# A change to a kernel

A Trainium2 kernel in Tile. Each change is traced through the code before it is run; then its result is given, and at the end why.

## The inputs

From the reference program:

~~~python
kernel_name = 'mk_cond_resid_d1_seqx_r2_26c2ff'
_drawn_inputs = setup_inputs
def setup_inputs(seed: int=0):
    np.random.seed(seed)
    _w = jnp.asarray
    def _rec_inputs():
        import jax
        import jax.numpy as jnp
        _rk = jax.random.key(seed)
        x = -0.000125 + 0.9999 * jax.random.normal(jax.random.fold_in(_rk, 1), (32, 512, 512), jnp.float32)
        _lenS = 512 - jax.random.randint(jax.random.fold_in(_rk, 7), (32,), 0, max(1, 512 // 4) + 1, jnp.int32)
        _lenS2 = 512 - jax.random.randint(jax.random.fold_in(_rk, 8), (32,), 0, max(1, 512 // 4) + 1, jnp.int32)
        cond_1024 = -0.00493535 + 1.00056 * jax.random.normal(jax.random.fold_in(_rk, 11), (32, 512), jnp.float32)
        return (x, cond_1024)
    x, cond_1024 = _rec_inputs()
    def _L0_cond_setup():
        import jax, jax.numpy as jnp
        import numpy as np
        import math
        N, T, D, H = (64, 256, 512, 512)
        def lstm_forward(x, h0, Wx, Wh, b):
            Hd = h0.shape[1]
            xW = jnp.einsum('ntd,dg->ntg', x, Wx) + b
            c0 = jnp.zeros_like(h0)
            def step(carry, xw_t):
                prev_h, prev_c = carry
                a = xw_t + prev_h @ Wh
                i = jax.nn.sigmoid(a[:, :Hd])
                f = jax.nn.sigmoid(a[:, Hd:2 * Hd])
                o = jax.nn.sigmoid(a[:, 2 * Hd:3 * Hd])
                g = jnp.tanh(a[:, 3 * Hd:])
                next_c = f * prev_c + i * g
                next_h = o * jnp.tanh(next_c)
                return ((next_h, next_c), next_h)
            (_, _), hs = jax.lax.scan(step, (h0, c0), jnp.swapaxes(xW, 0, 1))
            return jnp.swapaxes(hs, 0, 1)
        key = jax.random.key(seed)
        k1, k2, k3, k4 = jax.random.split(key, 4)
        x = jax.random.normal(k1, (N, T, D), dtype=jnp.float32)
        h0 = jax.random.normal(k2, (N, H), dtype=jnp.float32)
        Wx = jax.random.normal(k3, (D, 4 * H), dtype=jnp.float32) / math.sqrt(D)
        Wh = jax.random.normal(k4, (H, 4 * H), dtype=jnp.float32) / math.sqrt(H)
        b = jnp.zeros((4 * H,), dtype=jnp.float32)
        return {'x': x, 'h0': h0, 'Wx': Wx, 'Wh': Wh, 'b': b}
    _L0_cond_all = _L0_cond_setup()
    _L0_cond_in = {k: v for k, v in _L0_cond_all.items() if k in ('Wx', 'Wh', 'b')}
    del _L0_cond_all
    return {'x': x, 'cond_1024': cond_1024, 'L0_cond_Wx': _L0_cond_in['Wx'], 'L0_cond_Wh': _L0_cond_in['Wh'], 'L0_cond_b': _L0_cond_in['b']}
def setup_inputs(seed=0):
    import zlib
    import numpy as np
    out = dict(_drawn_inputs(seed))
    spreads = {'L0_cond_b': (0.0, 0.1)}
    factors = {}
    for name, (base, spread) in spreads.items():
        noise = np.random.default_rng([zlib.crc32(name.encode()), seed]).standard_normal(out[name].shape)
        drawn = base * np.exp(spread * noise) if base else spread * noise
        out[name] = jnp.asarray(drawn.astype(out[name].dtype))
    for name, factor in factors.items():
        out[name] = (out[name] * factor).astype(out[name].dtype)
    return out
~~~

## The kernel

This version passes the check below. Parts that the changes do not touch are left out, as marked.

~~~python
from bisect import insort
from contextlib import ExitStack
from itertools import count as count_from
import concourse.bass as bass
import concourse.tile as tile
from concourse import mybir
from concourse._compat import with_exitstack
F32 = mybir.dt.float32
AF = mybir.ActivationFunctionType
PSUM = bass.MemoryType.PSUM
DRAM = bass.MemoryType.DRAM
P = 128
B = 32
T = 512
NJ = 4
G = 4
IFG = 3 * P
ROW = 8
NROWS = T // ROW
C = 256
MO = 4
A_OPS = [('add', 2, 3), ('add', 1, 8), ('add', 0, 9), ('add', 6, 7), ('sub', 11, 0), ('sub', 6, 4), ('sub', 13, 2), ('sub', 12, 1), ('add', 1, 3), ('add', 13, 16), ('add', 5, 8), ('add', 3, 5), ('add', 4, 18), ('sub', 6, 0), ('sub', 4, 11), ('add', 5, 22), ('add', 19, 21), ('sub', 7, 19)]
A_OF = [0, 8, 0, 1, 9, 10, 11, 1, 12, 14, 15, 17, 16, 5, 13, 18, 2, 19, 20, 4, 21, 22, 23, 24, 25, 7]
B_OF = [[(2, 1), (3, 1)], [(6, 1)], [(3, 1), (0, -1)], [(4, 1), (6, 1)], [(0, 1), (6, 1)], [(0, 1)], [(1, 1), (3, 1)], [(4, 1), (7, -1)], [(1, 1), (3, 1), (4, 1), (6, 1), (5, -1), (7, -1)], [(3, 1), (0, -1)], [(4, 1), (6, 1), (5, -1), (7, -1)], [(0, 1), (7, -1)], [(4, 1), (0, -1)], [(5, 1)], [(3, 1), (7, -1)], [(1, 1), (6, 1), (2, -1)], [(2, 1), (6, -1)], [(1, 1), (6, 1), (2, -1), (5, -1)], [(2, 1), (1, -1)], [(1, 1)], [(0, 1), (2, 1), (5, 1), (7, 1), (1, -1), (3, -1), (4, -1), (6, -1)], [(1, 1), (3, 1), (7, -1)], [(7, 1)], [(1, 1), (4, 1), (6, 1), (2, -1), (5, -1), (7, -1)], [(4, 1), (7, -1)], [(5, 1), (7, 1), (1, -1), (3, -1)]]
C_OPS = [('sub', 4, 1), ('sub', 26, 3), ('sub', 26, 5), ('sub', 2, 28), ('sub', 3, 28), ('sub', 0, 29), ('sub', 29, 7), ('sub', 6, 32), ('add', 3, 32), ('sub', 33, 8), ('add', 8, 0), ('sub', 9, 27), ('add', 35, 10), ('sub', 11, 7), ('add', 37, 39), ('add', 27, 12), ('add', 39, 12), ('sub', 14, 40), ('sub', 13, 15), ('sub', 1, 15), ('sub', 16, 44), ('add', 1, 16), ('sub', 46, 17), ('sub', 45, 18), ('add', 13, 19), ('sub', 19, 49), ('sub', 20, 2), ('sub', 52, 42), ('sub', 21, 19), ('add', 6, 54), ('add', 14, 55), ('add', 14, 54), ('add', 53, 22), ('add', 55, 22), ('sub', 23, 17), ('add', 56, 60), ('add', 58, 61), ('add', 24, 61), ('add', 52, 63), ('sub', 63, 36), ('sub', 25, 57), ('sub', 25, 65)]
C_OF = [30, 38, 31, 34, 41, 48, 47, 43, 62, 50, 51, 59, 64, 66, 67, 56]
R = len(A_OF)
PAIR_A_OPS = [('add', 0, 1), ('add', 2, 3), ('add', 0, 3), ('sub', 1, 3), ('sub', 2, 0), ('sub', 5, 0), ('sub', 1, 9)]
PAIR_A_OF = [4, 5, 0, 1, 0, 3, 6, 7, 8, 8, 9, 3, 5, 10]
PAIR_B = [22, 5, 19, 13, 14, 12, 11, 24, 2, 16, 26, 17, 18, 1]
PAIR_C_OPS = [('add', 2, 3), ('add', 0, 4), ('add', 1, 4), ('add', 1, 5), ('add', 0, 5), ('add', 18, 6), ('sub', 16, 6), ('add', 19, 7), ('add', 20, 8), ('add', 2, 10), ('add', 23, 9), ('sub', 24, 11), ('add', 23, 12), ('add', 24, 12), ('add', 26, 13)]
PAIR_C_OF = [21, 14, 28, 15, 17, 25, 27, 22]
B_OF.append([(1, 1), (6, 1), (2, -1)])
PER = ROW * MO
HEAD = 6 * ROW
TAIL = 2 * ROW
NSB = (T - HEAD - TAIL) // PER
END = HEAD + NSB * PER
assert END + TAIL == T
LEAD = 25
NODES = 10
FIXED = 160
ROOM = 4300
FIRST_SUMS = 1200
BETWEEN = 1300
HEAD_ROOM = 5000
FILL_ROOM = 3000
HALF_ROOM = 2000
SPACING = 5
LATE_ORDER = (1, 0, 2, 3, (0, (0, 1)), (0, (2, 3)))
COPIED = (23, 24, 25)
SLACK = [2, 2, 2, 8]
PAIR_SLACK = [2, 6]
AHEAD = 5
RAW_FIRST = 4
def rows_by_use():
    found = []
    def visit(v):
        if v < 2 * MO:
            found.append(v // 2)
        else:
            visit(A_OPS[v - 2 * MO][1])
            visit(A_OPS[v - 2 * MO][2])
    for v in A_OF:
        visit(v)
    return list(dict.fromkeys(found))
ROWS_AT = rows_by_use()
PAIR_ROW = 2
UNITS = (
# ... lines 70 to 74 left out
EARLY = 2
RESIDENT = (0, 1, 5)
B_AT = [B_OF.index(b) for b in B_OF]
B_OPS = [
# ... lines 79 to 119 left out
def check_sums():
    value = {b: {b: 1} for b in range(8)}
    for op in B_OPS:
        if isinstance(op, int):
            continue
        n, how, a, b = op
        total = dict(value[a])
        for block, sign in value[b].items():
            total[block] = total.get(block, 0) + (sign if how == "add" else -sign)
        value[8 + n] = {block: sign for block, sign in total.items() if sign}
    for n, terms in enumerate(B_OF):
        assert len(terms) == 1 or value[8 + B_AT[n]] == dict(terms)
check_sums()
PAIR_AT = len(UNITS)
PAIRS = len(PAIR_A_OF)
SECOND_AT = PAIR_AT + PAIRS
OFF = 16
START_STEP = HEAD - LEAD
START = START_STEP + OFF
UNIT_AT = list(range(len(UNITS)))
def second_begin(n):
    return n + n * (START - SECOND_AT - PAIRS) // PAIRS
def begin(n):
    half, at = divmod(n, R // 2)
    return PER // 2 * half + at + (at >= 5) + (at >= 9)
def streamed(n):
    return len(B_OF[n]) > 1 or B_OF[n][0][0] not in RESIDENT
LAST = START + PER * (NSB - 1) + begin(R - 1)
HALVES = LAST + 3 - OFF
LOAD_AT = (2, 14, 15)
WH_AT = {k: 2 + k for k in range(NJ)}
KEPT_AT = (11, 4, 12)
XW_AT = 11
MADE_AHEAD, ON_POOL = 3, 5
MAKES_AT = {2: (1, 2), 9: (0, 1), 10: (2, PAIRS - RAW_FIRST - 1)}
LATE_ROW = END // ROW
LATE_END = END + ROW + 4
LATE_AT = [LAST + 2 + SPACING * u for u in range(NJ + 2)]
LATE_PLAN = (
# ... lines 159 to 164 left out
FILL_FROM, FILL_TO = LAST + 4, T - 3 + OFF
# ... lines 166 to 171 left out
        for _, a, b in a_ops:
# ... lines 173 to 175 left out
        for _, a, b in c_ops:
# ... lines 177 to 180 left out
        for i, (_, a, b) in enumerate(c_ops):
# ... lines 182 to 197 left out
        def done_at(n):
            return begin(n) + 4
# ... lines 200 to 208 left out
class Run:
    def __init__(self, scheme, at, row):
        self.scheme, self.at, self.row = scheme, at, row
CYCLE = Scheme(
    MO, A_OPS, A_OF, list(range(R)), C_OPS, C_OF, begin, lambda n: n % (R // 2) in (4, 8, 12), COPIED, SLACK
)
FIRST_PAIR, SECOND_PAIR = (
# ... lines 216 to 218 left out
RUNS = [Run(FIRST_PAIR, PAIR_AT, PAIR_ROW), Run(SECOND_PAIR, SECOND_AT, PAIR_ROW + 2)] + [
    Run(CYCLE, START + PER * sb, HEAD // ROW + MO * sb) for sb in range(NSB)
]
AT_FIRST = ((4, (4,)), (3, (2, 3)), (2, (7,)), (0, (1,)), (1, (6,)), (0, (5,)))
IN_STEPS = ((4, (4,)), (2, (7,)), (0, (1,)), (1, (6,)), (0, (5,)), (1, (5,)), (3, (2, 3)))
# ... lines 224 to 235 left out
):
    nc = tc.nc
    const = ctx.enter_context(tc.tile_pool(name="const", bufs=1))
    xpool = ctx.enter_context(tc.tile_pool(name="xpool", bufs=7))
    spool = ctx.enter_context(tc.tile_pool(name="spool", bufs=4))
    rpool = ctx.enter_context(tc.tile_pool(name="rpool", bufs=1))
    upool = ctx.enter_context(tc.tile_pool(name="upool", bufs=1))
    opool = ctx.enter_context(tc.tile_pool(name="opool", bufs=2))
    work = ctx.enter_context(tc.tile_pool(name="work", bufs=1))
    dram = ctx.enter_context(tc.tile_pool(name="dram", bufs=1, space=DRAM))
    psum = ctx.enter_context(tc.tile_pool(name="psum", bufs=1, space=PSUM))
    gates = [psum.tile([P, G * P], F32, name=f"gates_{i}") for i in range(2)]
    accs = [psum.tile([P, 2, C], F32, name=f"acc_{i}") for i in range(2)]
    p5 = psum.tile([P, 2, C], F32, name="p5")
    pps = [psum.tile([P, 2, C], F32, name=f"pp_{i}") for i in range(3)]
    bias_t = const.tile([P, G * NJ], F32, name="bias_t")
    bias_sb = const.tile([P, G * P], F32, name="bias_sb")
    h_init = const.tile([P, NJ, B], F32, name="h_init")
    wh_sb = const.tile([P, NJ, NJ, 2 * C], F32, name="wh_sb")
    raw_sb = const.tile([P, 8, 4, C], F32, name="raw_sb")
    raw = [raw_sb[:, i] for i in range(8)]
    tt_sb = const.tile([P, 8, 4, C], F32, name="tt_sb")
    tt_ = [tt_sb[:, i] for i in range(8)]
    rows, xw, stored = {}, {}, {}
    def load_row(i, a=0, b=ROW, queue=nc.sync):
        if i not in rows:
            rows[i] = xpool.tile([P, ROW, NJ, B], F32, name=f"row_{i}", tag="row")
        queue.dma_start(
            out=rows[i][:, a:b].rearrange("p t q b -> p (t q b)"),
            in_=x[i][:, a * P : b * P],
        )
    xr = {}
    def load_residual(t):
        m = xr[t] = xr[t + 1] = opool.tile([P, 2, NJ, B], F32, name=f"xr_{t}", tag="xr")
        i, a = divmod(t, ROW)
        nc.sync.dma_start(
            out=m.rearrange("p t q b -> p (t q b)"),
            in_=x[i][:, a * P : (a + 2) * P],
        )
    load_row(0, 0, 4, nc.scalar)
    load_row(0, 4, 8, nc.scalar)
    c_init = work.tile([P, P], F32, name="c_init", tag="c", bufs=2)
# ... lines 278 to 290 left out
    def load_wh(k):
        nc.sync.dma_start(out=wh_sb[:, k].rearrange("p j c -> p (j c)"), in_=wh[:, k])
    def t_pair(j):
        w, t = raw_sb[:, j::NJ], tt_sb[:, j::NJ]
        return [
            lambda: nc.vector.tensor_sub(t[:, :, 0::3], w[:, :, 1::2], w[:, :, 0:2]),
            lambda: nc.vector.tensor_sub(t[:, :, 1], w[:, :, 3], t[:, :, 0]),
            lambda: nc.vector.tensor_sub(t[:, :, 2], w[:, :, 2], t[:, :, 1]),
        ]
    def t_sums(i):
        w, t = raw[i], tt_[i]
        return [
            lambda: nc.vector.tensor_sub(t[:, 0::3], w[:, 1::2], w[:, 0:2]),
            lambda: nc.vector.tensor_sub(t[:, 1], w[:, 3], t[:, 0]),
            lambda: nc.vector.tensor_sub(t[:, 2], w[:, 2], t[:, 1]),
        ]
    def raw_factor(i, s):
        return raw[i][:, {1: 0, 2: 2, 3: 3}[s]] if s in (1, 2, 3) else tt_[i][:, {4: 2, 5: 0, 6: 1, 7: 3}[s]]
    PLACE = {1: (0, 0), 5: (0, 1), 6: (0, 2), 4: (1, 0), 7: (1, 1), 2: (1, 2), 3: (1, 3)}
    kept = {
        n: (
            dram.tile([P, 3 * C], F32, name=f"keep_a_{n}"),
            dram.tile([P, 4 * C], F32, name=f"keep_b_{n}"),
# ... lines 314 to 317 left out
    def keep(n, parts):
        a, b = kept[n]
        if len(parts) == 2:
            nc.sync.dma_start(out=a, in_=parts[0].rearrange("p n c -> p (n c)"))
            nc.sync.dma_start(out=b, in_=parts[1].rearrange("p n c -> p (n c)"))
            return
        a, b = (t.rearrange("p (n c) -> p n c", c=C) for t in kept[n])
        for to, part in zip((a[:, 0:1], a[:, 1:3], b[:, 0:2], b[:, 2:4]), parts):
            nc.sync.dma_start(out=to, in_=part)
    def parts_of(i):
        return raw[i][:, 0:1], tt_[i][:, 0:2], tt_[i][:, 2:4], raw[i][:, 2:4]
    def ring(n, name):
        return (
            rpool.tile([P, 3, C], F32, name=f"wa_{name}", tag="wa", bufs=3),
            rpool.tile([P, 4, C], F32, name=f"wb_{name}", tag="wb", bufs=4),
        )
    def views(t):
        a, b = t
        return (a[:, 0:1], a[:, 1:3]) + ((b[:, 0:2], b[:, 2:4]) if b is not None else ())
    def sources(u):
        return parts_of(u) if isinstance(u, int) else views(u)
    def combine(engine, to, how, a, b, parts):
        for part in parts:
            fn = engine.tensor_add if how == "add" else engine.tensor_sub
            fn(sources(to)[part], sources(a)[part], sources(b)[part])
    state = {}
    A_PART, B_PART, WHOLE = (0, 1), (2, 3), (0, 1, 2, 3)
    scratch = []
    def scratch_tile(i):
        return xpool.tile([P, ROW, NJ, B], F32, name=f"scratch_{i}", tag="row").rearrange("p t q b -> p (t q b)")
    def scratch_set(a, b):
        return a.rearrange("p (n c) -> p n c", c=C)[:, 0:3], b.rearrange("p (n c) -> p n c", c=C)
    late, stored_sums, waiting = [], set(), []
    def keep_now(n, t):
        keep(n, sources(t) if isinstance(t, int) else t)
        stored_sums.update((n, half) for half in range(2))
    def make_now(engine, t, how, a, b, n=None):
        combine(engine, t, how, a, b, WHOLE)
        if n is not None:
            keep_now(n, t)
    def make_soon(at, t, how, a, b, n):
        push(
            at + 2,
            7 * C + 3 * FIXED,
            lambda: make_now(nc.vector, t, how, a, b, n),
            lambda _: state["window"] >= at,
        )
    pair_factors = {}
    def make_for_pair(m, n, how, a, b):
        job = jobs[PAIR_AT + RAW_FIRST + m]
        assert n == B_AT[PAIR_B[RAW_FIRST + m]]
        def go():
            job.ring = pair_factors[n] = [rpool.tile([P, 3, C], F32, name=f"wa_make_{n}", tag="wa", bufs=3), None]
            combine(nc.gpsimd if m < ON_POOL else nc.vector, job.ring, how, a(), b(), A_PART)
            waiting.append((0 if m >= MADE_AHEAD else KEPT_AT[m], n, job.ring, 0))
        def rest():
            job.ring[1] = rpool.tile([P, 4, C], F32, name=f"wb_make_{n}", tag="wb", bufs=4)
            combine(nc.gpsimd, job.ring, how, a(), b(), B_PART)
            waiting.append((0 if m >= MADE_AHEAD else KEPT_AT[m], n, job.ring, 1))
        if m < MADE_AHEAD:
            go()
            rest()
        elif m < ON_POOL:
            job.first, job.rest = go, rest
        else:
            job.rest = rest
            push(
                job.w - 0.5,
                3 * C + FIXED,
                go,
                lambda _: state["window"] >= job.w - 1 and len(pair_factors) == m,
            )
    def one(u):
        return lambda: u
    def made_for(n):
        return lambda: pair_factors[n]
    PAIR_MAKES = (
        (14, "sub", one(3), one(7)),
        (12, "sub", one(4), one(0)),
        (11, "sub", one(0), one(7)),
        (7, "sub", one(4), one(7)),
        (2, "sub", one(3), one(0)),
        (16, "sub", one(2), one(6)),
        (15, "sub", one(1), made_for(16)),
        (17, "sub", made_for(15), one(5)),
        (18, "sub", one(2), one(1)),
    )
    def head(v):
        for entry in [entry for entry in waiting if entry[0] <= v]:
            waiting.remove(entry)
            _, n, t, half = entry
            nc.sync.dma_start(out=kept[n][half], in_=t[half].rearrange("p n c -> p (n c)"))
            stored_sums.add((n, half))
        pool = nc.gpsimd
        state["window"] = v
        if v == 2:
            rows[PAIR_ROW + 2] = xpool.tile([P, ROW, NJ, B], F32, name=f"row_{PAIR_ROW + 2}", tag="row")
            unit_free.append(rows[PAIR_ROW + 2].rearrange("p (h t) q b -> p h (t q b)", h=2))
            scratch.extend(ring(None, name) for name in ("early_0", "early_1"))
        if v == 4:
            tiles = [scratch_tile(i) for i in range(2)]
            extra.append(tiles[0].rearrange("p (h c) -> p h c", h=2))
            late.append(tiles[1])
            scratch.append(scratch_set(tiles[1], tiles[0]))
            make_now(pool, scratch[2], "add", 4, 6)
            make_now(pool, scratch[1], "sub", scratch[2], 5)
            make_soon(4, scratch[0], "add", 1, 3, 6)
            make_soon(6, scratch[2], "sub", scratch[0], 7, 21)
            make_soon(7, scratch[0], "add", scratch[0], scratch[1], 8)
            make_soon(8, scratch[2], "sub", 5, scratch[2], 25)
        if v == 5:
            keep_now(3, scratch[2])
            make_now(pool, scratch[1], "sub", scratch[1], 7)
        if v == 6:
            keep_now(10, scratch[1])
        if v == 9:
            make_now(pool, scratch[1], "sub", scratch[1], 2)
            make_now(pool, scratch[1], "add", scratch[1], 1)
        if v == 10:
            keep_now(23, scratch[1])
        if v in MAKES_AT:
            lo, hi = MAKES_AT[v]
            for m in range(lo, hi):
                make_for_pair(m, *PAIR_MAKES[m])
        if v == PAIR_AT + 4:
            pair_free.extend(
                spool.tile([P, 2, 2 * C], F32, name=f"slot_h{i}", tag="sums", bufs=2) for i in range(2)
            )
        if v == PAIR_AT + 5:
            pair_free.extend(t for t in unit_free if any(t is u for u in spare + pair_slots))
            pair_free.append(extra[0])
        if v == SECOND_AT - 2:
            scratch[:] = [scratch_set(late[0], scratch_tile(2))]
            make_now(pool, scratch[0], "add", 0, 6, 4)
        if v == SECOND_AT:
            make_now(pool, scratch[0], "add", 2, 3, 0)
        if v == SECOND_AT + 2:
            for t, k in zip(scratch[0], kept[23]):
                nc.sync.dma_start(out=t.rearrange("p n c -> p (n c)"), in_=k)
        if v == SECOND_AT + 3:
            make_now(pool, scratch[0], "sub", 0, scratch[0])
        if v == SECOND_AT + 1:
            keep_now(22, 7)
        if v == SECOND_AT + 2:
            keep_now(1, 6)
        if v == SECOND_AT + 4:
            make_now(pool, scratch[0], "sub", scratch[0], 3, 20)
            free.extend(as_slot(t[4]) for t in (raw, tt_))
        if v == SECOND_AT + 5:
            free.extend(as_slot(t[7]) for t in (raw, tt_))
        if v == SECOND_AT + 6:
            free.extend(as_slot(t[i]) for i in (2, 3, 6) for t in (raw, tt_))
        if v == SECOND_AT + 8:
            assert len(pair_free) == 6
            pair_free[:] = [t for t in pair_free if t is not extra[0]]
            for t in pair_free:
                if any(t is u for u in pair_slots):
                    node_free.extend(pair[:, e] for pair, u in zip(node_pairs[3:], pair_slots) if u is t for e in range(2))
                else:
                    free.append(t)
            pair_free.clear()
    def inner_sums(a, s):
        v = nc.vector
        return [s[:, g] for g in range(4)], [
            lambda: v.tensor_add(s[:, 0], a(1, 0), a(1, 1)),
            lambda: v.tensor_sub(s[:, 1], s[:, 0], a(0, 0)),
            lambda: v.tensor_sub(s[:, 2], a(0, 0), a(1, 0)),
            lambda: v.tensor_sub(s[:, 3], a(0, 1), s[:, 1]),
        ]
    def block(src):
        return lambda g, e: src[:, 4 * g : 4 * g + 4, e]
    def raw_block(i, k):
        return rows[i][:, :, 2 * k : 2 * k + 2]
    due, order = [], count_from(0)
    def push(window, columns, fn, ready):
        insort(due, (window, next(order), columns, fn, ready))
    def run_due(v, room):
# ... lines 495 to 507 left out
    node_pairs = [const.tile([P, 2, ROW, 2, B], F32, name=f"nodes_{i}") for i in range(NODES // 2)]
    node_free = [pair[:, e] for pair in node_pairs[:3] for e in range(2)]
    def node(sb, v):
        if v < 2 * sb.scheme.mo:
            return raw_block(sb.row + v // 2, v % 2)
        return nodes[sb, v]
    def node_done(sb, v):
        if v < 2 * sb.scheme.mo:
            return
        node_uses[sb, v] -= 1
        if node_uses[sb, v] == 0:
            node_free.append(nodes.pop((sb, v)))
    def push_sums(job, sb, n):
        mo, a_ops, a_of = sb.scheme.mo, sb.scheme.a_ops, sb.scheme.a_of
        def want(v):
# ... lines 523 to 527 left out
            node_uses[sb, v] = sb.scheme.node_uses[v]
            def make():
                dst = nodes[sb, v] = node_free.pop(0)
                fn = nc.vector.tensor_add if how == "add" else nc.vector.tensor_sub
                fn(dst, node(sb, a), node(sb, b))
                node_done(sb, a)
                node_done(sb, b)
# ... lines 535 to 542 left out
        def push_sum(i, fn):
            def go():
                s[i] = spool.tile([P, 4, B], F32, name=f"s{i}_{sb.at}_{n}", tag=f"s{i}", bufs=(4, 6, 4, 4)[i])
                fn(nc.vector, block(node(sb, a_of[n])))
            push(
                job.w + i,
                P,
                go,
                lambda v: v + 1 >= job.w + i
                and (a_of[n] < 2 * mo or (sb, a_of[n]) in nodes)
                and (i % 2 == 0 or s[i // 2] is not None),
            )
# ... lines 555 to 558 left out
    def left(a, s, sums):
        if s in (1, 2, 4):
            return a(*{1: (0, 0), 2: (0, 1), 4: (1, 1)}[s])
        return sums[{5: 0, 6: 1, 7: 2, 3: 3}[s]]
    jobs = {}
    count = 0
    def new_job(w, late5=False):
        nonlocal count
        job = Job()
        job.w, job.w5 = w, w + late5
        job.acc = accs[w % 2][:, w // 2 % 2]
        job.pp = pps[2 * count % 3], pps[(2 * count + 1) % 3]
        count += 1
        jobs[w] = job
        return job
    def product(job, s, part=None):
        early = job.w < EARLY
        first = gates[job.w].rearrange("p (n c) -> p n c", c=C) if early else job.pp[0]
# ... lines 577 to 598 left out
        for late, ss in AT_FIRST if v < OFF else IN_STEPS:
# ... lines 600 to 607 left out
        for late, parts in enumerate(LATE_PLAN):
# ... lines 609 to 615 left out
        job = jobs.get(v - 1)
        if job and job.w >= EARLY:
            copy_first(job)
        for job in (jobs.get(v - 1), jobs.get(v - 2)):
# ... lines 620 to 625 left out
    def evacuate_at_first(v):
        finish_halves(v)
        second_sum(v)
        third_sum(v)
        job = jobs.get(v - 1)
        if job and job.w >= EARLY:
            copy_first(job)
            copy_fifth(job)
    def finish_halves(v):
        taken = 0
        for half, late in ((1, 5), (0, 4)):
            job = jobs.get(v - late)
            if job:
                taken += job.finish(half)
        return taken
    def second_sum(v):
        job = jobs.get(v - 2)
        if not job or job.w < EARLY:
            return 0
        nc.vector.tensor_add(job.pu[:, 1], job.acc, job.p5)
        return C + FIXED
    def third_sum(v):
        job = jobs.get(v - 3)
        if not job:
            return 0
        if job.w >= EARLY:
            nc.scalar.copy(job.pp[0], job.pu)
        nc.scalar.copy(job.pp[1][:, 0], job.acc)
        nc.vector.tensor_add(job.pp[1][:, 1], job.acc, job.p5)
        return C + FIXED
    def copy_first(job):
        job.pu = upool.tile([P, 2, C], F32, name=f"pu_{job.w}", tag="pu", bufs=4)
        nc.scalar.copy(job.pu[:, 0], job.acc)
    def copy_fifth(job):
        job.p5 = upool.tile([P, C], F32, name=f"p5_{job.w}", tag="p5", bufs=4)
        nc.scalar.copy(job.p5, p5[:, job.w if job.w < EARLY else 0])
    spare = [const.tile([P, 2, 2 * C], F32, name="slot")]
    free = []
# ... lines 664 to 666 left out
    for run in RUNS:
        run.pool = pair_free if run.scheme is FIRST_PAIR else free
    def as_slot(t):
        return t.rearrange("p (h n) c -> p h (n c)", h=2)
    def store(i, j, f):
        if i not in stored:
            stored[i] = dram.tile([ROW, P, 2 * C], F32, name=f"xw_{i}", tag="xw", bufs=8)
        to = stored[i].rearrange("(g t) p c -> t p g c", g=2)
        for t in range(4):
            nc.sync.dma_start(out=to[t, j * B : (j + 1) * B], in_=f[t * B : (t + 1) * B])
    def store_half(i, h, js, f):
        if i not in stored:
            stored[i] = dram.tile([ROW, P, 2 * C], F32, name=f"xw_{i}", tag="xw", bufs=8)
        to = stored[i].rearrange("(u g t) p c -> u t p g c", u=2, g=2)
        for at, j in enumerate(js):
            for t in range(2):
                lo = (2 * at + t) * B
                nc.sync.dma_start(out=to[h, t, j * B : (j + 1) * B], in_=f[lo : lo + B])
    def half_block(src, h):
        return lambda g, e: src[:, 4 * h + 2 * g : 4 * h + 2 * g + 2, e]
    def half_factors(i, h, js, made):
        return lambda s: [
            (left(half_block(raw_block(i, k), h), s, made[k]), [raw_factor(NJ * k + j, s) for j in js])
            for k in range(2)
        ]
    def finish_unit(job, i, j, pool=unit_free):
        def finish(half):
            if half == 0:
                job.f = pool.pop(0)
# ... lines 696 to 709 left out
    def last_use(sb, v):
        c = sb.scheme
        return [u for u in (c.c_ops[v - c.r][1:] if v >= c.r else ()) if left_uses.get((sb, u)) == 1 and u not in c.c_of]
    def slot(sb, v):
        ends = last_use(sb, v)
        if ends:
            sums[sb, v] = sums[sb, ends[0]]
            moved.add((sb, ends[0]))
        else:
            sums[sb, v] = sb.pool.pop(0)
        left_uses[sb, v] = sb.scheme.uses[v]
    def used(sb, v):
        if (sb, v) in left_uses:
            left_uses[sb, v] -= 1
            if left_uses[sb, v] == 0:
                f = sums.pop((sb, v))
                if (sb, v) not in moved:
                    sb.pool.append(f)
    def put_out(sb, v):
        for at, u in enumerate(sb.scheme.c_of):
            if u == v:
                i, j = divmod(at, NJ)
                store(sb.row + i, j, sums[sb, v])
                used(sb, v)
    def add(c, v):
        return nc.vector.tensor_add if c.c_ops[v - c.r][0] == "add" else nc.vector.tensor_sub
    def finish_late(job, i, j):
        finish = finish_unit(job, i, j, free)
        def both(half):
            return finish(0) + finish(1) if half else 0
        return both
    def finish_product(job, sb, n):
        c = sb.scheme
        def finish(half):
            pp = job.pp[half].rearrange("p n c -> p (n c)")
            if n in c.copied:
# ... lines 746 to 748 left out
            def source(v):
                return pp if v == n else sums[sb, v][:, half]
# ... lines 751 to 764 left out
            for v in c.by_ready[n]:
                if v in c.at_half:
                    put_out(sb, v)
                    continue
                def go(v=v):
                    _, a, b = c.c_ops[v - c.r]
                    slot(sb, v)
                    add(c, v)(sums[sb, v], sums[sb, a], sums[sb, b])
                    used(sb, a)
                    used(sb, b)
                    put_out(sb, v)
# ... lines 776 to 784 left out
    def flat(bank):
        return bank if len(bank.shape) == 2 else bank.rearrange("p n c -> p (n c)")
    def direct(t, bank, qs=range(4), cols=slice(0, 2 * C)):
        i, a = divmod(t, ROW)
        for q in qs:
# ... lines 790 to 799 left out
    def keep_direct(t, bank, room):
        xw[t] = room
        nc.vector.tensor_add(xw[t], flat(bank), bias_sb)
# ... lines 803 to 806 left out
    def tail_room():
        if not node_free:
            f = free.pop(0)
            node_free.extend(f[:, e].rearrange("p (t e b) -> p t e b", t=ROW, e=2) for e in range(2))
        return node_free.pop(0).rearrange("p t e b -> p (t e b)")
# ... lines 812 to 825 left out
    def fill_bias(t):
        xw[t] = upool.tile([P, G * P], F32, name=f"xw_{t}", tag="xw", bufs=4)
        nc.scalar.copy(xw[t], bias_sb)
    def load_xw(t):
        i, a = divmod(t, ROW)
        nc.gpsimd.dma_start(out=xw[t], in_=stored[i][a], accum_op=mybir.AluOpType.add)
    halves = gates[HALVES % 2], gates[(HALVES + 1) % 2]
    HP = P // 2
    def half(a, m):
        return a.rearrange("p (g u) -> p g u", u=P)[:, :, m * HP : (m + 1) * HP]
    def bank_half(m):
        return halves[m][:, 0 : G * HP].rearrange("p (g u) -> p g u", u=HP)
    def seed_half(t, m):
        if t < T:
            nc.scalar.copy(bank_half(m), half(xw[t], m))
    def seed_first(t):
        if t == HALVES:
            seed_half(t, 0)
        elif t < HALVES:
            nc.scalar.copy(gates[t % 2][:, 0:IFG], xw[t][:, 0:IFG])
    def seed_last(t):
        if t == HALVES:
            seed_half(t, 1)
        elif t < HALVES:
            nc.scalar.copy(gates[(t + 1) % 2][:, IFG:], xw[t][:, IFG:])
    state.update(c=c_init, ht=h_init)
    ig = work.tile([P, P], F32, name="ig")
    def h_part(t):
        for g, cols in ((gates[t % 2], slice(0, IFG)), (gates[(t + 1) % 2], slice(IFG, G * P))):
            for k in range(NJ):
                for j in range(NJ):
                    nc.tensor.matmul(
                        g[j * B : (j + 1) * B, cols],
                        state["ht"][:, k, :],
                        wh_sb[:, k, j, cols],
                        start=False,
                        stop=True,
                        skip_group_check=True,
                    )
# ... lines 865 to 877 left out
    def x_last():
        state["x"] = work.tile([P, P], F32, name="x_last")
        nc.vector.transpose(state["x"], xr[T - 1][:, 1].rearrange("p q b -> p (q b)"))
    def cell(t):
        n, tt = divmod(t, ROW)
        s = work.tile([P, G, P], F32, name=f"s_{t}", tag="s")
        fc = work.tile([P, P], F32, name=f"fc_{t}", tag="fc")
        c = work.tile([P, P], F32, name=f"c_{t}", tag="c", bufs=2)
        tc_t, h = ig, fc
        ht = work.tile([P, NJ, B], F32, name=f"ht_{t}", tag="ht", bufs=3)
# ... lines 888 to 900 left out
    def cell_halves(t):
        n, tt = divmod(t, ROW)
        s = work.tile([P, G, P], F32, name=f"s_{t}", tag="s")
        fc = work.tile([P, P], F32, name=f"fc_{t}", tag="fc")
        c = work.tile([P, P], F32, name=f"c_{t}", tag="c", bufs=2)
        ht = work.tile([P, NJ, B], F32, name=f"ht_{t}", tag="ht", bufs=3) if t < T - 1 else None
        us = [slice(m * HP, (m + 1) * HP) for m in range(2)]
        def gates_of(m):
            g, u = bank_half(m), us[m]
            nc.scalar.activation(s[:, 0:2, u], g[:, 0:2], AF.Sigmoid)
            nc.scalar.activation(s[:, 2, u], g[:, 2], AF.Tanh)
            nc.scalar.activation(s[:, 3, u], g[:, 3], AF.Sigmoid)
        def sums_of(m):
            u = us[m]
            nc.vector.tensor_mul(fc[:, u], s[:, 1, u], state["c"][:, u])
            nc.vector.tensor_mul(ig[:, u], s[:, 0, u], s[:, 2, u])
            nc.vector.tensor_add(c[:, u], fc[:, u], ig[:, u])
        def end_of(m):
            u = us[m]
            nc.vector.tensor_mul(fc[:, u], s[:, 3, u], ig[:, u])
            if t == T - 1:
                nc.vector.tensor_add(ig[:, u], fc[:, u], state["x"][:, u])
            else:
                nc.vector.transpose(ht[:, 2 * m : 2 * m + 2].rearrange("p q b -> p (q b)"), fc[:, u])
# ... lines 925 to 944 left out
    def put_step(t):
        n, tt = divmod(t, ROW)
        ht = state["ht"]
        if tt % 2 == 0:
            state["oc"] = opool.tile([P, 2, NJ, B], F32, name=f"oc_{t}", tag="oc")
        (nc.gpsimd if t < T - 3 else nc.vector).tensor_add(state["oc"][:, tt % 2], xr[t][:, tt % 2], ht)
        if tt % 2 == 1 or t == T - 2:
            m = tt % 2 + 1
            nc.sync.dma_start(
                out=out[n][:, (tt + 1 - m) * P : (tt + 1) * P],
                in_=state["oc"][:, 0:m].rearrange("p t q b -> p (t q b)"),
            )
    for u, (i, j) in zip(UNIT_AT, UNITS):
        job = new_job(u)
        job.kind = (i, j)
# ... lines 960 to 964 left out
        job = new_job(w, True)
        job.kind = (None, j)
        job.acc, job.pp = jobs[LATE_AT[0]].acc, jobs[LATE_AT[0]].pp
    head_sums = {}
    def prepare(v):
        job = jobs.get(v)
        ops = []
        if job is None or job.w >= PAIR_AT:
            return ops
        i, j = job.kind
        x = lambda g, e: rows[i][:, 4 * g : 4 * g + 4, e::2]
        if i not in head_sums:
            both = spool.tile([P, 4, 4, 2, B], F32, name=f"s_h{i}", tag="sums", bufs=2)
            head_sums[i], ops = inner_sums(x, both)
        job.factors = lambda s: [
            (left(x, s, head_sums[i])[:, :, k], raw_factor(NJ * k + j, s)) for k in range(2)
        ]
        job.finish = finish_unit(job, i, j)
        job.release = lambda: None
        return ops
    later = [w for w in sorted(jobs) if w >= PAIR_AT]
    def announce(v):
        while later and later[0] <= v + AHEAD:
            job = jobs[later.pop(0)]
            describe(job, *job.kind)
    def describe_half(job, h, js):
        row = LATE_ROW + 1
        if not late_half:
            def begin():
                f = free.pop(0).rearrange("p k (g t b) -> p k g t b", g=8, t=2)
                for k in range(2):
                    made, more = inner_sums(half_block(raw_block(row, k), h), f[:, k, 0:4])
                    late_half.append(made)
                    half_ops.extend(more)
                half_ops.pop(0)()
# ... lines 1000 to 1006 left out
        job.factors = lambda s: half_factors(row, h, js, late_half)(s)
        job.finish = finish_late(job, row, (h, js))
    late_half, half_ops = [], []
    def describe_late(job, j):
        def make(i):
            def begin():
                if not late_pairs:
                    assert len(node_free) == NODES
                    node_free.clear()
                    late_pairs.extend(node_pairs)
                tt_[i] = late_pairs.pop(0).rearrange("p m t e b -> p (m t e b)").rearrange("p (n c) -> p n c", c=C)
                ops.extend(t_sums(i))
                ops.pop(0)()
            ops = []
            late_made[i] = []
            for m, columns in enumerate((2 * C, C, C)):
                def go(m=m):
                    (begin if m == 0 else ops.pop(0))()
                    late_made[i].append(m)
                push(
                    job.w - 2 + 0.75 * m,
                    columns,
                    go,
                    lambda v, m=m: v >= LAST + 4 and len(late_made[i]) == m,
                )
# ... lines 1032 to 1038 left out
            def both():
                f = free.pop(0).rearrange("p k (g t b) -> p k g t b", g=4, t=4)
                for k in range(2):
                    head_sums[LATE_ROW, k], more = inner_sums(block(raw_block(LATE_ROW, k)), f[:, k])
                    late_ops.extend(more)
                late_ops.pop(0)()
# ... lines 1045 to 1051 left out
        job.factors = lambda s: [
            (left(block(raw_block(LATE_ROW, k)), s, head_sums[LATE_ROW, k]), raw_factor(NJ * k + j, s)) for k in range(2)
        ]
        job.finish = finish_late(job, LATE_ROW, j)
    late_ops, late_made, late_pairs = [], {}, []
    def describe(job, sb, n):
        if sb is None:
            describe_late(job, n)
            return
        factor = B_AT[sb.scheme.b_of[n]]
        job.factor, job.kept = factor, kept.get(factor)
        if sb.scheme is FIRST_PAIR or sb.scheme is SECOND_PAIR and n == 0:
            job.kept = None
        if job.kept is None and n >= RAW_FIRST and sb.scheme is FIRST_PAIR and n < PAIRS - 1:
            right = lambda s: job.ring[PLACE[s][0]][:, PLACE[s][1]]
        elif job.kept is None:
            right = lambda s: raw_factor(B_OF[factor][0][0], s)
        else:
            right = lambda s: job.ring[PLACE[s][0]][:, PLACE[s][1]]
        left_of = sb.scheme.a_of[n]
        job.factors = lambda q: [(left(block(node(sb, left_of)), q, job.sums), right(q))]
        job.finish = finish_product(job, sb, n)
        job.release = lambda: node_done(sb, left_of)
        push_sums(job, sb, n)
    again = [i for i in range(8) if i not in RESIDENT][1::2]
    def fetch(v):
        job = jobs.get(v + 2)
        if job and LATE_AT[0] > job.w >= PAIR_AT and job.kept:
            assert {(job.factor, 0), (job.factor, 1)} <= stored_sums, (v, job.factor)
            job.ring = [rpool.tile([P, 3, C], F32, name=f"wa_{job.w}", tag="wa", bufs=3), None]
            nc.sync.dma_start(out=job.ring[0].rearrange("p n c -> p (n c)"), in_=job.kept[0])
        job = jobs.get(v)
        if job and LATE_AT[0] > job.w >= PAIR_AT and job.kept:
            job.ring[1] = rpool.tile([P, 4, C], F32, name=f"wb_{job.w}", tag="wb", bufs=4)
            nc.sync.dma_start(out=job.ring[1].rearrange("p n c -> p (n c)"), in_=job.kept[1])
        following = jobs.get(v + 1)
        if following and hasattr(following, "first"):
            following.first()
        if job and hasattr(job, "rest"):
            job.rest()
        if v in (LAST - 4, LAST - 2):
            load_row(END // ROW + (v - LAST + 4) // 2)
        for i in [i for i in range(8) if i not in RESIDENT][2 * (v - LAST) - 2 : 2 * (v - LAST)] if v > LAST else ():
            if i in again:
                f = free.pop(0)
                raw[i] = f.rearrange("p h (n c) -> p (h n) c", c=C)
            else:
                raw[i] = rpool.tile([P, 4, C], F32, name=f"raw_again_{i}", tag="wb", bufs=4)
            nc.sync.dma_start(out=raw[i].rearrange("p n c -> p (n c)"), in_=wx[i])
        sb, rest = divmod(v + 8 - START, PER)
        for k, at in WH_AT.items():
            if v == at:
                load_wh(k)
        if v in LOAD_AT:
            load_row(3 + LOAD_AT.index(v))
        if rest < MO and 0 <= sb < NSB:
            load_row(HEAD // ROW + MO * sb + ROWS_AT[rest])
    with tc.manual_schedule():
        warm = work.tile([P, G, P], F32, name="warm", tag="s")
# ... lines 1111 to 1122 left out
        first, second = jobs[0], jobs[1]
# ... lines 1124 to 1179 left out
        for k in range(T):
            if k % 2 == 0 and k + 2 < T:
                load_residual(k + 2)
            (h_part if k < HALVES else h_halves)(k)
            v = k + OFF
            if v < START:
                head(v)
            announce(v)
            for op in prepare(v):
                op()
            room = HEAD_ROOM if v < START - 4 else ROOM if k < HALVES - 1 else HALF_ROOM
            run_due(v, room - evacuate(v, room))
            products(v)
# ... lines 1193 to 1204 left out
_INS = ["x", "cond_1024", "L0_cond_Wx", "L0_cond_Wh", "L0_cond_b"]
# ... lines 1206 to 1221 left out
def kernel(**inputs):
# ... lines 1223 to 1228 left out
    arrays, args = {}, []
    for name in _INS:
        a = _laid_out(name, _np.asarray(inputs[name]))
        arrays[f"in_{name}_dram"] = a
        args.append(nc.dram_tensor(f"in_{name}_dram", a.shape, _mybir.dt.from_np(a.dtype), kind="ExternalInput").ap())
    args.append(nc.dram_tensor("out_0_dram", (NROWS, P, ROW * P), F32, kind="ExternalOutput").ap())
# ... lines 1235 to 1244 left out
~~~

## The check

Each version is built for the chip and then run in the instruction-level simulator with its race detector on. The run must end, and the outputs must be finite and agree with the reference within bounds. A version can fail by a data race, a semaphore race, a deadlock, NaN or inf, wrong values, a read of memory that it has not written, or a refusal by the build. The simulator fills memory that was never written with NaN and refuses most reads of bytes that still belong to an earlier tile. Tile gives a tile its slot at its first write; tiles of one tag take their slots in the order in which the code first writes them, while other ready work may be reordered; a deadlock over slots is found when the kernel is built.

## Change 1, to the kernel above

~~~diff
--- before.py
+++ after.py
@@ -148,10 +148,38 @@
 HALVES = LAST + 3 - OFF
 LOAD_AT = (2, 14, 15)
 WH_AT = {k: 2 + k for k in range(NJ)}
-KEPT_AT = (11, 4, 12)
+EARLY_SUMS = (
+    (12, 2, 5, None, "sub", 4, 0),
+    (18, 4, 6, 2, "sub", 2, 1),
+    (16, 4, 6.5, 0, "sub", 2, 6),
+    (15, 5, 7, 1, "sub", 1, 8),
+    (17, 6, 7.5, 2, "sub", 9, 5),
+    (2, 6, 8, 0, "sub", 3, 0),
+    (7, 7, 8.5, 1, "sub", 4, 7),
+    (14, 7, 9, None, "sub", 3, 7),
+    (11, 8, 9.5, None, "sub", 0, 7),
+)
+LATE_SUMS = (
+    (4, 16, 18, "add", 0, 6, True),
+    (0, 18, 20, "add", 2, 3, True),
+    (3, 20, 22, "add", 4, 6, True),
+    (10, 22, 24, "sub", 8, 5, False),
+    (10, 22, 25, "sub", 8, 7, True),
+    (23, 26, 28, "sub", 8, 2, False),
+    (23, 26, 29, "add", 8, 1, True),
+    (20, 30, 32, "sub", 0, 8, False),
+    (20, 30, 33, "sub", 8, 3, True),
+    (6, 34, 36, "add", 1, 3, True),
+    (21, 36, 38, "sub", 8, 7, True),
+    (25, 38, 40, "sub", 5, 8, True),
+    (8, 42, 43, "add", 8, 1, False),
+    (8, 42, 44, "add", 8, 3, True),
+)
+RELOADS = ((41, 10),)
+SINGLES = ((23, 22, 7), (24, 1, 6))
+RELEASES = ((26, 4), (28, 6), (35, 2), (42, 7), (46, 3))
+EARLY_SINGLES = (1, 22)
 XW_AT = 11
-MADE_AHEAD, ON_POOL = 3, 5
-MAKES_AT = {2: (1, 2), 9: (0, 1), 10: (2, PAIRS - RAW_FIRST - 1)}
 LATE_ROW = END // ROW
 LATE_END = END + ROW + 4
 LATE_AT = [LAST + 2 + SPACING * u for u in range(NJ + 2)]
@@ -347,98 +375,53 @@
         return xpool.tile([P, ROW, NJ, B], F32, name=f"scratch_{i}", tag="row").rearrange("p t q b -> p (t q b)")
     def scratch_set(a, b):
         return a.rearrange("p (n c) -> p n c", c=C)[:, 0:3], b.rearrange("p (n c) -> p n c", c=C)
-    late, stored_sums, waiting = [], set(), []
+    late, stored_sums = [], set()
     def keep_now(n, t):
         keep(n, sources(t) if isinstance(t, int) else t)
         stored_sums.update((n, half) for half in range(2))
-    def make_now(engine, t, how, a, b, n=None):
-        combine(engine, t, how, a, b, WHOLE)
-        if n is not None:
-            keep_now(n, t)
-    def make_soon(at, t, how, a, b, n):
-        push(
-            at + 2,
-            7 * C + 3 * FIXED,
-            lambda: make_now(nc.vector, t, how, a, b, n),
-            lambda _: state["window"] >= at,
-        )
-    pair_factors = {}
-    def make_for_pair(m, n, how, a, b):
-        job = jobs[PAIR_AT + RAW_FIRST + m]
-        assert n == B_AT[PAIR_B[RAW_FIRST + m]]
-        def go():
-            job.ring = pair_factors[n] = [rpool.tile([P, 3, C], F32, name=f"wa_make_{n}", tag="wa", bufs=3), None]
-            combine(nc.gpsimd if m < ON_POOL else nc.vector, job.ring, how, a(), b(), A_PART)
-            waiting.append((0 if m >= MADE_AHEAD else KEPT_AT[m], n, job.ring, 0))
-        def rest():
-            job.ring[1] = rpool.tile([P, 4, C], F32, name=f"wb_make_{n}", tag="wb", bufs=4)
-            combine(nc.gpsimd, job.ring, how, a(), b(), B_PART)
-            waiting.append((0 if m >= MADE_AHEAD else KEPT_AT[m], n, job.ring, 1))
-        if m < MADE_AHEAD:
-            go()
-            rest()
-        elif m < ON_POOL:
-            job.first, job.rest = go, rest
-        else:
-            job.rest = rest
+    def make(n, at, by, to, how, a, b, keeps=True):
+        done = []
+        def part(k):
+            t = to()
+            combine(nc.vector, t, how, a() if callable(a) else a, b() if callable(b) else b, (k,))
+            done.append(k)
+            if keeps and k % 2:
+                half = k // 2
+                nc.sync.dma_start(out=kept[n][half], in_=t[half].rearrange("p n c -> p (n c)"))
+                stored_sums.add((n, half))
+        for k in range(4):
             push(
-                job.w - 0.5,
-                3 * C + FIXED,
-                go,
-                lambda _: state["window"] >= job.w - 1 and len(pair_factors) == m,
+                by + k / 8,
+                (1 if k == 0 else 2) * C,
+                lambda k=k: part(k),
+                lambda _, k=k: state["window"] >= at and len(done) == k,
             )
-    def one(u):
-        return lambda: u
-    def made_for(n):
-        return lambda: pair_factors[n]
-    PAIR_MAKES = (
-        (14, "sub", one(3), one(7)),
-        (12, "sub", one(4), one(0)),
-        (11, "sub", one(0), one(7)),
-        (7, "sub", one(4), one(7)),
-        (2, "sub", one(3), one(0)),
-        (16, "sub", one(2), one(6)),
-        (15, "sub", one(1), made_for(16)),
-        (17, "sub", made_for(15), one(5)),
-        (18, "sub", one(2), one(1)),
-    )
+    def in_ring(n):
+        job = jobs[PAIR_AT + PAIR_B.index(n)]
+        def to():
+            if not hasattr(job, "ring"):
+                job.ring = ring(None, f"make_{n}")
+            return job.ring
+        return to
+    S = [lambda i=i: scratch[i] for i in range(5)]
+    def reload(n, t):
+        for to, k in zip(t, kept[n]):
+            nc.sync.dma_start(out=to.rearrange("p n c -> p (n c)"), in_=k)
     def head(v):
-        for entry in [entry for entry in waiting if entry[0] <= v]:
-            waiting.remove(entry)
-            _, n, t, half = entry
-            nc.sync.dma_start(out=kept[n][half], in_=t[half].rearrange("p n c -> p (n c)"))
-            stored_sums.add((n, half))
-        pool = nc.gpsimd
         state["window"] = v
         if v == 2:
-            rows[PAIR_ROW + 2] = xpool.tile([P, ROW, NJ, B], F32, name=f"row_{PAIR_ROW + 2}", tag="row")
+            for i in (PAIR_ROW + 1, PAIR_ROW + 2):
+                rows[i] = xpool.tile([P, ROW, NJ, B], F32, name=f"row_{i}", tag="row")
             unit_free.append(rows[PAIR_ROW + 2].rearrange("p (h t) q b -> p h (t q b)", h=2))
             scratch.extend(ring(None, name) for name in ("early_0", "early_1"))
-        if v == 4:
+            in_ring(12)()
             tiles = [scratch_tile(i) for i in range(2)]
             extra.append(tiles[0].rearrange("p (h c) -> p h c", h=2))
+            scratch.append(scratch_set(tiles[1], tiles[0]))
             late.append(tiles[1])
-            scratch.append(scratch_set(tiles[1], tiles[0]))
-            make_now(pool, scratch[2], "add", 4, 6)
-            make_now(pool, scratch[1], "sub", scratch[2], 5)
-            make_soon(4, scratch[0], "add", 1, 3, 6)
-            make_soon(6, scratch[2], "sub", scratch[0], 7, 21)
-            make_soon(7, scratch[0], "add", scratch[0], scratch[1], 8)
-            make_soon(8, scratch[2], "sub", 5, scratch[2], 25)
-        if v == 5:
-            keep_now(3, scratch[2])
-            make_now(pool, scratch[1], "sub", scratch[1], 7)
-        if v == 6:
-            keep_now(10, scratch[1])
-        if v == 9:
-            make_now(pool, scratch[1], "sub", scratch[1], 2)
-            make_now(pool, scratch[1], "add", scratch[1], 1)
-        if v == 10:
-            keep_now(23, scratch[1])
-        if v in MAKES_AT:
-            lo, hi = MAKES_AT[v]
-            for m in range(lo, hi):
-                make_for_pair(m, *PAIR_MAKES[m])
+            for args in EARLY_SUMS:
+                n, at, by, to, how, a, b = args
+                make(n, at, by, S[to] if isinstance(to, int) else in_ring(n), how, *(u if u < 8 else S[u - 8] for u in (a, b)))
         if v == PAIR_AT + 4:
             pair_free.extend(
                 spool.tile([P, 2, 2 * C], F32, name=f"slot_h{i}", tag="sums", bufs=2) for i in range(2)
@@ -446,27 +429,19 @@
         if v == PAIR_AT + 5:
             pair_free.extend(t for t in unit_free if any(t is u for u in spare + pair_slots))
             pair_free.append(extra[0])
-        if v == SECOND_AT - 2:
-            scratch[:] = [scratch_set(late[0], scratch_tile(2))]
-            make_now(pool, scratch[0], "add", 0, 6, 4)
-        if v == SECOND_AT:
-            make_now(pool, scratch[0], "add", 2, 3, 0)
-        if v == SECOND_AT + 2:
-            for t, k in zip(scratch[0], kept[23]):
-                nc.sync.dma_start(out=t.rearrange("p n c -> p (n c)"), in_=k)
-        if v == SECOND_AT + 3:
-            make_now(pool, scratch[0], "sub", 0, scratch[0])
-        if v == SECOND_AT + 1:
-            keep_now(22, 7)
-        if v == SECOND_AT + 2:
-            keep_now(1, 6)
-        if v == SECOND_AT + 4:
-            make_now(pool, scratch[0], "sub", scratch[0], 3, 20)
-            free.extend(as_slot(t[4]) for t in (raw, tt_))
-        if v == SECOND_AT + 5:
-            free.extend(as_slot(t[7]) for t in (raw, tt_))
-        if v == SECOND_AT + 6:
-            free.extend(as_slot(t[i]) for i in (2, 3, 6) for t in (raw, tt_))
+        if v == OFF:
+            scratch.append(scratch_set(late[0], scratch_tile(2)))
+            for n, at, by, how, a, b, keeps in LATE_SUMS:
+                make(n, at, by, S[3], how, *(u if u < 8 else S[u - 5] for u in (a, b)), keeps)
+        for at, n in RELOADS:
+            if v == at:
+                reload(n, scratch[3])
+        for at, n, i in SINGLES:
+            if v == at:
+                keep_now(n, i)
+        for at, i in RELEASES:
+            if v == at:
+                free.extend(as_slot(t[i]) for t in (raw, tt_))
         if v == SECOND_AT + 8:
             assert len(pair_free) == 6
             pair_free[:] = [t for t in pair_free if t is not extra[0]]
@@ -1060,9 +1035,9 @@
             return
         factor = B_AT[sb.scheme.b_of[n]]
         job.factor, job.kept = factor, kept.get(factor)
-        if sb.scheme is FIRST_PAIR or sb.scheme is SECOND_PAIR and n == 0:
+        if hasattr(job, "ring") or factor in EARLY_SINGLES and sb.scheme in (FIRST_PAIR, SECOND_PAIR) and job.w < SECOND_AT + 4:
             job.kept = None
-        if job.kept is None and n >= RAW_FIRST and sb.scheme is FIRST_PAIR and n < PAIRS - 1:
+        if hasattr(job, "ring"):
             right = lambda s: job.ring[PLACE[s][0]][:, PLACE[s][1]]
         elif job.kept is None:
             right = lambda s: raw_factor(B_OF[factor][0][0], s)
@@ -1084,11 +1059,6 @@
         if job and LATE_AT[0] > job.w >= PAIR_AT and job.kept:
             job.ring[1] = rpool.tile([P, 4, C], F32, name=f"wb_{job.w}", tag="wb", bufs=4)
             nc.sync.dma_start(out=job.ring[1].rearrange("p n c -> p (n c)"), in_=job.kept[1])
-        following = jobs.get(v + 1)
-        if following and hasattr(following, "first"):
-            following.first()
-        if job and hasattr(job, "rest"):
-            job.rest()
         if v in (LAST - 4, LAST - 2):
             load_row(END // ROW + (v - LAST + 4) // 2)
         for i in [i for i in range(8) if i not in RESIDENT][2 * (v - LAST) - 2 : 2 * (v - LAST)] if v > LAST else ():
@@ -1182,7 +1152,7 @@
                 load_residual(k + 2)
             (h_part if k < HALVES else h_halves)(k)
             v = k + OFF
-            if v < START:
+            if v < START + 8:
                 head(v)
             announce(v)
             for op in prepare(v):
~~~

### Trace

1. Hunks in order.
 - Constants: `KEPT_AT`, `MADE_AHEAD`, `ON_POOL` and `MAKES_AT` go. The tables `EARLY_SUMS`, `LATE_SUMS`, `RELOADS`, `SINGLES`, `RELEASES` and `EARLY_SINGLES` come.
 - Helpers: `make_now`, `make_soon`, `make_for_pair` and `waiting` go. `make` (four vector parts, stores on `nc.sync`), `in_ring`, `S` and `reload` come. Tags `wa` (3) and `wb` (4), and DRAM `kept`, are touched.
 - `head`: row 3 and both scratch tiles (tag `row`, 7 slots) are named at v=2. `scratch[3]` comes at v=16, lives longer, and the releases into `free` are spread out.
 - `describe`: a job with a `ring` drops `kept`; early singles read `raw`.
 - `fetch`: the `first`/`rest` calls go.
 - Loop: `head` runs while `v < START + 8`.

2. Windows. `HEAD` = 48, so `START` = 48 - 25 + 16 = 39. Four units for each of rows 0 and 1 give `PAIR_AT` = 8, consistent with `PAIR_ROW = 2`, and `SECOND_AT` = 22. The last `head` call is v=46, so `RELEASES` entry (46, 3) still fires. `UNITS` itself is left out.

3. Are the sums algebraically right? Early: 15 = 1 - (2 - 6), and 17 = 15 - 5; 12, 18, 16, 2, 7, 14 and 11 are plain differences that match `B_OF`. Late: 10 = (4+6) - 5 - 7; 23 = 10 - 2 + 1; 20 = 0 - 23 - 3, which gives +0+2+5+7-1-3-4-6. Then 6 = 1+3, 21 = 6 - 7, 25 = 5 - 21, and 8 = 10 + 1 + 3 after the reload. Each equals its `B_OF` entry.

4. Indices. `in_ring` is used for 12, 14 and 11 only, and all three are in `PAIR_B`. Factor 7, listed there as 24, goes to `S[1]`, so `PAIR_B.index` cannot fail. Early operands 8, 9 map to `S[0]`, `S[1]`; late operand 8 maps through `S[u - 5]` to `S[3]`. `scratch` holds two rings and one set after v=2, so the append at v=16 is index 3.

5. Parts. Part 0 is one block, parts 1 to 3 are two each, 7C in all. `if keeps and k % 2` stores half 0 after parts 0 and 1 and half 1 after parts 2 and 3. `sources` handles an integer or a pair. Operands are all SBUF F32 on VectorE, and the views start at partition 0, so the quadrant hazard of the Trainium skill's vector page does not arise.

6. Can a chained part read an unmade predecessor? Part k of 15 reads only part k of 16. The due keys are 6.5 + k/8 against 7 + k/8, and 16 is ready from window 4. The list is sorted by `insort`; the body of `run_due` is left out. Same-part dependence means skipping a large part does not expose a later one. In-place chains such as 23 are also part by part.

7. Is a scratch overwritten before its store? 17 rewrites `S[2]` from window 6 and 18 is due at 6 to 6.375; 2 rewrites `S[0]` after 15, whose last key is 7.375 against 8. The store DMA is emitted with the odd part, and Tile orders the later write behind that read. The reload at v=41 follows 25, ready from 38 and due at 40 to 40.375. Three windows of room precede it, though the last parts would be exposed if all that room were spent.

8. Ring slots. Early_0, early_1 and make_12 occupy the three `wa` slots. Make_14 (key 9) and make_11 (9.5) come after the last uses of early_0 (factor 2, key 8) and early_1 (factor 7, key 8.5). Their stores precede the new writes, so both are released by work already issued. `wb` has four slots and the same order.

9. Job 12 (factor 14) is announced at v=7 and its sum is not ready until window 7. Is `ring` absent when `describe` tests it? In the printed loop `announce` precedes `run_due`; the loop for v<16 is left out. If absent, `job.kept` stays set and `fetch(10)` asserts that both halves are stored and reloads the first; `fetch(12)` reloads the second. `make` does store factor 14, and the sum is ready from 7 with key 9, so either branch yields the same factor. The assertion is a narrow margin, not a shown failure. Job 14 (factor 11) is announced at 9 and ready from 8.

10. Streamed first-pair jobs: factors 7, 2, 16, 15, 17 and 18 run at windows 15 to 20, except that the fetch is two earlier: 13 for factor 7, whose key is 8.5 to 8.875. The cycle needs factor 8 at window 48, fetched at 46; its last key is 44.375. Factor 6 is fetched at 44 and due at 36. These assertions have time to hold.

11. Releases against reads. Block 4 is freed at 26, last read by factor 3 (keys to 22.375). Block 6 is freed at 28; the first pair's factor 1 job at window 21 reads it through 25. Block 2 at 35 follows 23 (28.375), 7 at 42 follows 21 (38.375), and 3 at 46 follows 8 (44.375). Second-pair `n == 0` at window 22 with factor 22 reads `raw[7]`, freed only at 42. The second pair's order is left out.

12. Does `free` run dry? Releases give two slots at 26, two at 28, and more from `pair_free` at 30. The first pair lived on six. The demand lies in `finish_product`, left out, so the supply is only seen to be leaner, not short.

13. Row slots. Rows 0 to 4 plus two scratches fill seven; row 5 and `scratch_2` replace rows 0 and 1. Now `scratch_1` and `scratch_2` last to v=45. At v=31 to 33 three loads take the slots of rows 2, 3 and `scratch_0`. The fourth, at 34, must wait for row 4 or 5. Does that block the sync queue for ever? Row 4's last reader is node 10 = 1 - 9, for the job at 37, so it is made by about 36. The ring DMAs for job 34 and ring a of job 35 are issued before that row load, inside `fetch`. VectorE and TensorE can therefore reach node 10 without anything queued behind the load. It is a stall, and the fourth row of the first cycle is first wanted near n=9, window 50.

14. Row 3's name at v=2: `load_row(3)` is also at v=2 in `fetch` and reuses `rows[3]` if `head` ran first. The order in the prologue is left out. The old row 4 allocation there was insensitive to it, whereas this one would drop a loaded tile if reversed. Nothing printed shows that reversal.

15. First reads at v=2: factor 12 needs `tt_[4]` and `tt_[0]`, made by `t_sums(4)` and `t_sums(0)`; the removed code read the same pair at v=2. The window-4 sums need blocks 1, 2 and 6, made for the first four units by window 3.

16. Weighing. No printed line fixes a fault. The riskiest new access is the fourth row load at 34 against the longer-lived scratch tiles, closed by node 10 not depending on DMAs behind it. After it come the `stored_sums` assertion for factor 14, the slot supply and the v=2 row name. The forecast is a pass, with a build refusal or a deadlock the likeliest alternatives.

Verdict before the run: it passes the check (chance of passing: 66 in 100).

### Result

The version deadlocked.

~~~text
DeadlockException: Deadlock detected!
Tile row_8_3153 (needed by I-3154, InstDMACopy from kernel.py::291) is waiting for a slot of tag 'row' of pool 'xpool' (bufs=7); all of that tag's slots are held by row_4_295, row_5_1169, row_6_2846, row_7_2953, row_9_3051, scratch_1_303, scratch_2_1208.
If the tiles on a line above must be live at the same time, raise bufs= for their tag or give some of them another tag.
  line 1205, in kernel: with _tile.TileContext(nc) as tc:
~~~

## Trying a fix

Step 13 named this wait but called it a stall. `ROWS_AT` is 0, 1, 3, 2, so `fetch` loads rows 6, 7, 9 and 8 at v=31 to 34. `scratch_1` and `scratch_2`, now `scratch[3]` until the sums of factor 8 near 44, hold two of seven slots; with `row_4` to `row_7` and `row_9` none is left for `row_8`. Step 13 overlooked the stores that `make` puts on `nc.sync` behind that load. Factor 6's stores from window 34 queue there; factor 21, ready from 36, overwrites `scratch[3]` and makes VectorE wait for them. Job 35's second ring tile queues there too, so TensorE stops by 37. The last readers of `row_4` and `row_5` likely follow. The line at fault is the longer-lived scratch. Row 8 is first wanted by job n=9 at 50, announced at 45, so its load can wait; a further slot would cost 4 KiB a partition.

~~~diff
--- before.py
+++ after.py
@@ -1075,6 +1075,8 @@
         if v in LOAD_AT:
             load_row(3 + LOAD_AT.index(v))
-        if rest < MO and 0 <= sb < NSB:
+        if rest < MO and 0 <= sb < NSB and (sb, rest) != (0, MO - 1):
             load_row(HEAD // ROW + MO * sb + ROWS_AT[rest])
+        if v == START + 3:
+            load_row(HEAD // ROW + ROWS_AT[MO - 1])
     with tc.manual_schedule():
         warm = work.tile([P, G, P], F32, name="warm", tag="s")
~~~

The load of row 8 moves to v=42. The last second-pair job is at 37 and its latest product part at 41, so every reader of rows 4 and 5 is issued before it, and a slot comes free without work queued behind the load. It still precedes the announcement at 45. The slot count stays seven. What remains is a fault hidden so far: the supply of `free`, or a left-out reader of row 8 or row 4. Chance of passing: 73 in 100.

The patched version passed the check.

The run confirms that loading the first cycle's row 8 at v=42 removes the deadlock; the patched version was not run on a chip. The patch cures the fault and gives up eight windows of early loading for that row. Which operation blocked VectorE or TensorE was not shown: "TensorE stops by 37" and the last readers of rows 4 and 5 rest partly on left-out lines. Whether factor 6's stores come behind the load at 34 is not shown either, because the place of `fetch` in the loop and the body of `run_due` are left out. Later cycles keep their four consecutive loads.

## Why change 1 failed

Tile gives a tile its slot at its first write. When a tag is full in a `tc.manual_schedule()` region, the wait is safe only if the last use that frees a slot needs nothing, directly or through other engines, that is queued behind that write; otherwise the wait closes a loop. Before the change both scratch tiles ended with factor 20 at `SECOND_AT + 4`, window 26, so rows 4 and 5 and the four new rows needed six slots of seven.

On a chip. The build stops while the instructions are being ordered, so no program exists and nothing reaches a chip.

The trace in hindsight. Step 13 went wrong. It found the load at 34 and its slot shortage, then closed with "It is a stall", having checked only the ring DMAs for job 34 and ring a of job 35. It assumed that VectorE and TensorE reach node 10 "without anything queued behind the load". Listing every `nc.sync` DMA coded after the load, the stores of `make` and ring b of job 35 among them, would have shown the risk.

Step 16 then rested on the same unproved claim.

Step 9's narrow margin for factor 14 is not the reported fault. The patched version leaves those lines as they were and passed, so the assertion held.

To carry over. When a change keeps scratch tiles of a shared tag alive longer, recount the live tiles at every later load of that tag. If one must wait, list all DMAs behind it on its queue and check whether the last use that frees a slot needs any of them, directly or through other engines.
